# Layer-norm application moved from GpSimd to VectorE, and the transposes with their evacuations moved one step earlier in the strip pipeline of the attention/MLP phase

A Trainium2 kernel in raw Bass, reviewed for correctness before it was run.

## The reference

~~~python
import numpy as np
import jax
import jax.numpy as jnp
def _softmax(x, axis=-1):
    return jax.nn.softmax(x, axis=axis)
def _gelu(x):
    return jax.nn.gelu(x, approximate=True)
def _silu(x):
    return jax.nn.silu(x)
def _sigmoid(x):
    return jax.nn.sigmoid(x)
def _layernorm(x, axis=-1, eps=1e-05):
    m = jnp.mean(x, axis=axis, keepdims=True)
    v = jnp.var(x, axis=axis, keepdims=True)
    return (x - m) / jnp.sqrt(v + eps)
def _scatter_add(tgt, idx, src, axis=0):
    return tgt.at[idx].add(src)
def _segment_sum(src, seg, n):
    return jax.ops.segment_sum(src, seg, n)
kernel_name = 'mk_conv_seq_d2_conv_nhwc256_r2_46553b'
def setup_inputs(seed: int=0):
    np.random.seed(seed)
    _w = jnp.asarray
    def _rec_inputs():
        import jax
        import jax.numpy as jnp
        _gk = jax.random.key(seed)
        x = -0.0002091 + 1 * jax.random.normal(jax.random.fold_in(_gk, 1), (32, 56, 56, 128), jnp.float32)
        return x
    x = _rec_inputs()
    def _L0_conv_setup():
        import jax, jax.numpy as jnp
        import numpy as np
        from jax import lax
        EPS = 0.001
        CARDINALITY = 32
        DN = ('NHWC', 'HWIO', 'NHWC')
        def _bn(x, gamma, beta, mean, var):
            return (x - mean) * lax.rsqrt(var + EPS) * gamma + beta
        key = jax.random.key(seed)
        ks = jax.random.split(key, 8)
        B, H, W = (32, 56, 56)
        F = 32
        mid = 2 * F
        cout = 4 * F
        x = jax.random.normal(ks[0], (B, H, W, cout), jnp.float32)
        w1 = jax.random.normal(ks[1], (1, 1, cout, mid), jnp.float32) * 0.05
        w2 = jax.random.normal(ks[2], (3, 3, mid // CARDINALITY, mid), jnp.float32) * 0.05
        w3 = jax.random.normal(ks[3], (1, 1, mid, cout), jnp.float32) * 0.05
        def bn_params(k, c):
            k1, k2, k3, k4 = jax.random.split(k, 4)
            gamma = 1.0 + 0.1 * jax.random.normal(k1, (c,), jnp.float32)
            beta = 0.1 * jax.random.normal(k2, (c,), jnp.float32)
            mean = 0.1 * jax.random.normal(k3, (c,), jnp.float32)
            var = jax.random.uniform(k4, (c,), jnp.float32) + 0.5
            return (gamma, beta, mean, var)
        g1, b1, m1, v1 = bn_params(ks[4], mid)
        g2, b2, m2, v2 = bn_params(ks[5], mid)
        g3, b3, m3, v3 = bn_params(ks[6], cout)
        return dict(x=x, w1=w1, g1=g1, b1=b1, m1=m1, v1=v1, w2=w2, g2=g2, b2=b2, m2=m2, v2=v2, w3=w3, g3=g3, b3=b3, m3=m3, v3=v3)
    _L0_conv_all = _L0_conv_setup()
    _L0_conv_in = {k: v for k, v in _L0_conv_all.items() if k in ('w1', 'g1', 'b1', 'm1', 'v1', 'w2', 'g2', 'b2', 'm2', 'v2', 'w3', 'g3', 'b3', 'm3', 'v3')}
    del _L0_conv_all
    def _L1_conv_setup():
        import jax, jax.numpy as jnp
        import numpy as np
        WS = (7, 7)
        SS = (3, 3)
        NUM_HEADS = 8
        NEG = -1000000000.0
        def _rel_index(ws):
            Wh, Ww = ws
            ch, cw = np.meshgrid(np.arange(Wh), np.arange(Ww), indexing='ij')
            coords = np.stack([ch, cw]).reshape(2, -1)
            rel = coords[:, :, None] - coords[:, None, :]
            rel = rel.transpose(1, 2, 0).astype(np.int64)
            rel[..., 0] += Wh - 1
            rel[..., 1] += Ww - 1
            rel[..., 0] *= 2 * Ww - 1
            return rel.sum(-1)
        def _swin_mask(H, W, ws, ss):
            img = np.zeros((H, W))
            hs = (slice(0, -ws[0]), slice(-ws[0], -ss[0]), slice(-ss[0], None)) if 0 < ss[0] < ws[0] else (slice(None),)
            wsl = (slice(0, -ws[1]), slice(-ws[1], -ss[1]), slice(-ss[1], None)) if 0 < ss[1] < ws[1] else (slice(None),)
            cnt = 0
            for h in hs:
                for w in wsl:
                    img[h, w] = cnt
                    cnt += 1
            m = img.reshape(H // ws[0], ws[0], W // ws[1], ws[1]).transpose(0, 2, 1, 3).reshape(-1, ws[0] * ws[1])
            diff = m[:, None, :] - m[:, :, None]
            return np.where(diff != 0, NEG, 0.0).astype(np.float32)
        def _coords_table(ws, h_times, ws_scalar, ws_scalar2, pow_para):
            Wh, Ww = ws
            ch = jnp.arange(-(Wh - 1), Wh, dtype=jnp.float32) / max(Wh - 1, 1)
            cw = jnp.arange(-(Ww - 1), Ww, dtype=jnp.float32) / max(Ww - 1, 1)
            tab = jnp.stack(jnp.meshgrid(ch, cw, indexing='ij'), axis=-1)
            tab = tab * h_times
            tab = jnp.sign(tab) * jnp.power(jnp.abs(tab) * ws_scalar + 1e-06, pow_para) / ws_scalar2
            return tab.reshape(-1, 2)
        def _ln(x, w, b):
            mu = x.mean(-1, keepdims=True)
            var = x.var(-1, keepdims=True)
            return (x - mu) / jnp.sqrt(var + 1e-05) * w + b
        key = jax.random.key(seed)
        ks = jax.random.split(key, 8)
        B, H, W, C = (32, 56, 56, 128)
        hid = 4 * C
        s = 0.02
        return {'x': jax.random.normal(ks[0], (B, H, W, C), jnp.float32), 'norm1_w': jnp.ones((C,), jnp.float32), 'norm1_b': jnp.zeros((C,), jnp.float32), 'qkv_w': jax.random.normal(ks[1], (3 * C, C), jnp.float32) * s, 'proj_w': jax.random.normal(ks[2], (C, C), jnp.float32) * s, 'proj_b': jnp.zeros((C,), jnp.float32), 'cpb_w1': jax.random.normal(ks[3], (256, 2), jnp.float32) * s, 'cpb_b1': jnp.zeros((256,), jnp.float32), 'cpb_w2': jax.random.normal(ks[4], (NUM_HEADS, 256), jnp.float32) * s, 'h_times': jnp.asarray(2.0, jnp.float32), 'pow_para': jnp.asarray(0.0, jnp.float32), 'ws_scalar': jnp.asarray(1.0, jnp.float32), 'ws_scalar2': jnp.asarray(2.0, jnp.float32), 'norm2_w': jnp.ones((C,), jnp.float32), 'norm2_b': jnp.zeros((C,), jnp.float32), 'fc1_w': jax.random.normal(ks[5], (hid, C), jnp.float32) * s, 'fc1_b': jnp.zeros((hid,), jnp.float32), 'fc2_w': jax.random.normal(ks[6], (C, hid), jnp.float32) * s, 'fc2_b': jnp.zeros((C,), jnp.float32)}
    _L1_conv_all = _L1_conv_setup()
    _L1_conv_in = {k: v for k, v in _L1_conv_all.items() if k in ('norm1_w', 'norm1_b', 'qkv_w', 'proj_w', 'proj_b', 'cpb_w1', 'cpb_b1', 'cpb_w2', 'h_times', 'pow_para', 'ws_scalar', 'ws_scalar2', 'norm2_w', 'norm2_b', 'fc1_w', 'fc1_b', 'fc2_w', 'fc2_b')}
    del _L1_conv_all
    return {'x': x, 'L0_conv_w1': _L0_conv_in['w1'], 'L0_conv_g1': _L0_conv_in['g1'], 'L0_conv_b1': _L0_conv_in['b1'], 'L0_conv_m1': _L0_conv_in['m1'], 'L0_conv_v1': _L0_conv_in['v1'], 'L0_conv_w2': _L0_conv_in['w2'], 'L0_conv_g2': _L0_conv_in['g2'], 'L0_conv_b2': _L0_conv_in['b2'], 'L0_conv_m2': _L0_conv_in['m2'], 'L0_conv_v2': _L0_conv_in['v2'], 'L0_conv_w3': _L0_conv_in['w3'], 'L0_conv_g3': _L0_conv_in['g3'], 'L0_conv_b3': _L0_conv_in['b3'], 'L0_conv_m3': _L0_conv_in['m3'], 'L0_conv_v3': _L0_conv_in['v3'], 'L1_conv_norm1_w': _L1_conv_in['norm1_w'], 'L1_conv_norm1_b': _L1_conv_in['norm1_b'], 'L1_conv_qkv_w': _L1_conv_in['qkv_w'], 'L1_conv_proj_w': _L1_conv_in['proj_w'], 'L1_conv_proj_b': _L1_conv_in['proj_b'], 'L1_conv_cpb_w1': _L1_conv_in['cpb_w1'], 'L1_conv_cpb_b1': _L1_conv_in['cpb_b1'], 'L1_conv_cpb_w2': _L1_conv_in['cpb_w2'], 'L1_conv_h_times': _L1_conv_in['h_times'], 'L1_conv_pow_para': _L1_conv_in['pow_para'], 'L1_conv_ws_scalar': _L1_conv_in['ws_scalar'], 'L1_conv_ws_scalar2': _L1_conv_in['ws_scalar2'], 'L1_conv_norm2_w': _L1_conv_in['norm2_w'], 'L1_conv_norm2_b': _L1_conv_in['norm2_b'], 'L1_conv_fc1_w': _L1_conv_in['fc1_w'], 'L1_conv_fc1_b': _L1_conv_in['fc1_b'], 'L1_conv_fc2_w': _L1_conv_in['fc2_w'], 'L1_conv_fc2_b': _L1_conv_in['fc2_b']}
def reference(x, L0_conv_w1, L0_conv_g1, L0_conv_b1, L0_conv_m1, L0_conv_v1, L0_conv_w2, L0_conv_g2, L0_conv_b2, L0_conv_m2, L0_conv_v2, L0_conv_w3, L0_conv_g3, L0_conv_b3, L0_conv_m3, L0_conv_v3, L1_conv_norm1_w, L1_conv_norm1_b, L1_conv_qkv_w, L1_conv_proj_w, L1_conv_proj_b, L1_conv_cpb_w1, L1_conv_cpb_b1, L1_conv_cpb_w2, L1_conv_h_times, L1_conv_pow_para, L1_conv_ws_scalar, L1_conv_ws_scalar2, L1_conv_norm2_w, L1_conv_norm2_b, L1_conv_fc1_w, L1_conv_fc1_b, L1_conv_fc2_w, L1_conv_fc2_b):
    import jax
    import jax.numpy as jnp
    def _L0_conv_ref(x, w1, g1, b1, m1, v1, w2, g2, b2, m2, v2, w3, g3, b3, m3, v3):
        import jax, jax.numpy as jnp
        import numpy as np
        from jax import lax
        EPS = 0.001
        CARDINALITY = 32
        DN = ('NHWC', 'HWIO', 'NHWC')
        def _bn(x, gamma, beta, mean, var):
            return (x - mean) * lax.rsqrt(var + EPS) * gamma + beta
        h = lax.conv_general_dilated(x, w1, (1, 1), 'SAME', dimension_numbers=DN)
        h = jax.nn.relu(_bn(h, g1, b1, m1, v1))
        h = lax.conv_general_dilated(h, w2, (1, 1), 'SAME', feature_group_count=CARDINALITY, dimension_numbers=DN)
        h = jax.nn.relu(_bn(h, g2, b2, m2, v2))
        h = lax.conv_general_dilated(h, w3, (1, 1), 'SAME', dimension_numbers=DN)
        h = _bn(h, g3, b3, m3, v3)
        return jax.nn.relu(h + x)
    def _L1_conv_ref(x, norm1_w, norm1_b, qkv_w, proj_w, proj_b, cpb_w1, cpb_b1, cpb_w2, h_times, pow_para, ws_scalar, ws_scalar2, norm2_w, norm2_b, fc1_w, fc1_b, fc2_w, fc2_b):
        import jax, jax.numpy as jnp
        import numpy as np
        WS = (7, 7)
        SS = (3, 3)
        NUM_HEADS = 8
        NEG = -1000000000.0
        def _rel_index(ws):
            Wh, Ww = ws
            ch, cw = np.meshgrid(np.arange(Wh), np.arange(Ww), indexing='ij')
            coords = np.stack([ch, cw]).reshape(2, -1)
            rel = coords[:, :, None] - coords[:, None, :]
            rel = rel.transpose(1, 2, 0).astype(np.int64)
            rel[..., 0] += Wh - 1
            rel[..., 1] += Ww - 1
            rel[..., 0] *= 2 * Ww - 1
            return rel.sum(-1)
        def _swin_mask(H, W, ws, ss):
            img = np.zeros((H, W))
            hs = (slice(0, -ws[0]), slice(-ws[0], -ss[0]), slice(-ss[0], None)) if 0 < ss[0] < ws[0] else (slice(None),)
            wsl = (slice(0, -ws[1]), slice(-ws[1], -ss[1]), slice(-ss[1], None)) if 0 < ss[1] < ws[1] else (slice(None),)
            cnt = 0
            for h in hs:
                for w in wsl:
                    img[h, w] = cnt
                    cnt += 1
            m = img.reshape(H // ws[0], ws[0], W // ws[1], ws[1]).transpose(0, 2, 1, 3).reshape(-1, ws[0] * ws[1])
            diff = m[:, None, :] - m[:, :, None]
            return np.where(diff != 0, NEG, 0.0).astype(np.float32)
        def _coords_table(ws, h_times, ws_scalar, ws_scalar2, pow_para):
            Wh, Ww = ws
            ch = jnp.arange(-(Wh - 1), Wh, dtype=jnp.float32) / max(Wh - 1, 1)
            cw = jnp.arange(-(Ww - 1), Ww, dtype=jnp.float32) / max(Ww - 1, 1)
            tab = jnp.stack(jnp.meshgrid(ch, cw, indexing='ij'), axis=-1)
            tab = tab * h_times
            tab = jnp.sign(tab) * jnp.power(jnp.abs(tab) * ws_scalar + 1e-06, pow_para) / ws_scalar2
            return tab.reshape(-1, 2)
        def _ln(x, w, b):
            mu = x.mean(-1, keepdims=True)
            var = x.var(-1, keepdims=True)
            return (x - mu) / jnp.sqrt(var + 1e-05) * w + b
        B, H, W, C = x.shape
        h = NUM_HEADS
        d = C // h
        scale = d ** (-0.5)
        nWh, nWw = (H // WS[0], W // WS[1])
        nW = nWh * nWw
        N = WS[0] * WS[1]
        shortcut = x
        y = _ln(x, norm1_w, norm1_b)
        y = jnp.roll(y, (-SS[0], -SS[1]), axis=(1, 2))
        win = y.reshape(B, nWh, WS[0], nWw, WS[1], C).transpose(0, 1, 3, 2, 4, 5).reshape(B * nW, N, C)
        qkv = (win @ qkv_w.T).reshape(B * nW, N, 3, h, d).transpose(2, 0, 3, 1, 4)
        q, k, v = (qkv[0], qkv[1], qkv[2])
        attn = jnp.einsum('bhnd,bhmd->bhnm', q, k) * scale
        tab = _coords_table(WS, jax.nn.softplus(h_times), jax.nn.softplus(ws_scalar), jax.nn.softplus(ws_scalar2), jax.nn.sigmoid(pow_para))
        tb = jax.nn.relu(tab @ cpb_w1.T + cpb_b1) @ cpb_w2.T
        idx = jnp.asarray(_rel_index(WS))
        bias = tb[idx.reshape(-1)].reshape(N, N, h).transpose(2, 0, 1)
        attn = attn + bias[None]
        mask = jnp.asarray(_swin_mask(H, W, WS, SS))
        attn = attn.reshape(B, nW, h, N, N) + mask[None, :, None]
        attn = jax.nn.softmax(attn.reshape(B * nW, h, N, N), axis=-1)
        out = jnp.einsum('bhnm,bhmd->bhnd', attn, v).transpose(0, 2, 1, 3).reshape(B * nW, N, C)
        out = out @ proj_w.T + proj_b
        out = out.reshape(B, nWh, nWw, WS[0], WS[1], C).transpose(0, 1, 3, 2, 4, 5).reshape(B, H, W, C)
        out = jnp.roll(out, (SS[0], SS[1]), axis=(1, 2))
        x = shortcut + out
        z = _ln(x, norm2_w, norm2_b)
        z = jax.nn.gelu(z @ fc1_w.T + fc1_b, approximate=False) @ fc2_w.T + fc2_b
        return x + z
    def _gn(v, G=32, eps=1e-05):
        B_, H_, W_, C_ = v.shape
        g = v.reshape(B_, H_, W_, G, C_ // G)
        m = jnp.mean(g, axis=(1, 2, 4), keepdims=True)
        s = jnp.var(g, axis=(1, 2, 4), keepdims=True)
        return ((g - m) / jnp.sqrt(s + eps)).reshape(v.shape)
    def _ln_c(v, eps=1e-06):
        m = jnp.mean(v, axis=-1, keepdims=True)
        s = jnp.var(v, axis=-1, keepdims=True)
        return (v - m) / jnp.sqrt(s + eps)
    def _ln_t(v, eps=1e-05):
        m = jnp.mean(v, axis=-1, keepdims=True)
        s = jnp.var(v, axis=-1, keepdims=True)
        return (v - m) / jnp.sqrt(s + eps)
    def _to_tokens(v):
        B_, H_, W_, C_ = v.shape
        return v.reshape(B_, H_ * W_, C_)
    def _from_tokens(t, like):
        return t.reshape(like.shape)
    x = _L0_conv_ref(x, L0_conv_w1, L0_conv_g1, L0_conv_b1, L0_conv_m1, L0_conv_v1, L0_conv_w2, L0_conv_g2, L0_conv_b2, L0_conv_m2, L0_conv_v2, L0_conv_w3, L0_conv_g3, L0_conv_b3, L0_conv_m3, L0_conv_v3)
    x = _L1_conv_ref(x, L1_conv_norm1_w, L1_conv_norm1_b, L1_conv_qkv_w, L1_conv_proj_w, L1_conv_proj_b, L1_conv_cpb_w1, L1_conv_cpb_b1, L1_conv_cpb_w2, L1_conv_h_times, L1_conv_pow_para, L1_conv_ws_scalar, L1_conv_ws_scalar2, L1_conv_norm2_w, L1_conv_norm2_b, L1_conv_fc1_w, L1_conv_fc1_b, L1_conv_fc2_w, L1_conv_fc2_b)
    return x
_drawn_inputs = setup_inputs
def setup_inputs(seed=0):
    import zlib
    import numpy as np
    out = dict(_drawn_inputs(seed))
    spreads = {'L1_conv_norm1_w': (1.0, 0.6),
     'L1_conv_norm1_b': (0.0, 0.8),
     'L1_conv_proj_b': (0.0, 0.1),
     'L1_conv_cpb_b1': (0.0, 2.0),
     'L1_conv_norm2_w': (1.0, 0.6),
     'L1_conv_norm2_b': (0.0, 2.0),
     'L1_conv_fc1_b': (0.0, 0.638),
     'L1_conv_fc2_b': (0.0, 0.1)}
    factors = {'L0_conv_w1': 2.81,
     'L0_conv_g1': 8.0,
     'L0_conv_b1': 8.0,
     'L0_conv_m1': 8.0,
     'L0_conv_v1': 8.0,
     'L0_conv_g2': 8.0,
     'L0_conv_v2': 8.0,
     'L0_conv_g3': 6.162,
     'L0_conv_v3': 3.496,
     'L1_conv_qkv_w': 3.404,
     'L1_conv_proj_w': 3.391,
     'L1_conv_cpb_w1': 35.611,
     'L1_conv_cpb_w2': 48.101}
    for name, (base, spread) in spreads.items():
        noise = np.random.default_rng([zlib.crc32(name.encode()), seed]).standard_normal(out[name].shape)
        drawn = base * np.exp(spread * noise) if base else spread * noise
        out[name] = jnp.asarray(drawn.astype(out[name].dtype))
    for name, factor in factors.items():
        out[name] = (out[name] * factor).astype(out[name].dtype)
    return out
~~~

## The kernel before

This version passed the check below.

Parts that the change does not touch are left out, as marked.

~~~python
import numpy as np
from collections import namedtuple
from contextlib import ExitStack
import concourse.bass as bass
from concourse import mybir
B, H, W, C = 32, 56, 56, 128
MID = 64
TAPS = 9
HEADS, D = 8, 16
WIN, SHIFT = 7, 3
N = WIN * WIN
STRIPS = H // WIN
WINS = W // WIN
PAIRS = WINS // 2
PT = 2 * N
ST = WINS * N
NS = B * STRIPS
QUADS = 4
HID = 4 * C
HC = HID // 128
REL = (2 * WIN - 1) ** 2
CPB = 256
BN_EPS, LN_EPS = 1e-3, 1e-5
NEG = -1e9
ROWS = 8
CHUNKS = H // ROWS
CT = 2 * W
TILES = ROWS * W // CT
CHT = ROWS * W
HP = W + 2
BPAIRS = B // 2
LEAD = 4
MOVES = PAIRS + 1
def shape_constants():
# ... lines 35 to 37 left out
    grid = np.stack([np.tile(g, 2 * WIN - 1), np.repeat(g, 2 * WIN - 1)], 0)
# ... lines 39 to 55 left out
    return c
class Strip:
    def __init__(self, k, c):
        self.k, self.c = k, c
        self.fixed = isinstance(k, int)
        self.n = c if self.fixed else 2 * k + c
        self.u = c % 2
        self.half = c // 2 if self.fixed else k + c // 2
    def back(self, d):
        return Strip(self.k, self.c - d)
    def there(self):
        return not self.fixed or 0 <= self.c < NS
def wait(e, sem, value):
    if not isinstance(value, int) or value > 0:
        e.wait_ge(sem, value)
def over_strips(e, body):
    for c in range(5):
        body(Strip(0, c))
    with e.Fori(0, (NS - 6) // 2) as k:
        body(Strip(k, 5))
        body(Strip(k, 6))
    for c in range(NS - 1, NS + 3):
        body(Strip(0, c))
def over_chunks(e, step):
    for c in range(CHUNKS + 2):
        step(0, c)
    with e.Fori(1, BPAIRS) as gp:
        for c in range(CHUNKS + 2):
            step(gp, c)
PREP = ["abs", "exp", "ln", "positive", "softplus", "denominator", "sigmoid", "recip", "product", "magnitude",
        "sign", "scaled", "exponent", "power", "signed", "tab", "hidden_ps", "hidden", "table_ps", "table",
        "half", "quarter", "bn_var", "bn_rstd", "bn_scale", "bn_shift", "bn_bias",
        "b3_var", "b3_rstd", "b3_scale", "b3_shift", "b3_bias", "w3", "w2", "border", "ones", "pads"]
def program(nc, a, out):
    fp32 = mybir.dt.float32
    ALU = mybir.AluOpType
    ACT = mybir.ActivationFunctionType
    AX = mybir.AxisListType
    ctx = ExitStack()
    with ctx:
        def sb(name, shape):
            return ctx.enter_context(nc.sbuf_tensor(name, shape, fp32))
        def sem(name):
            return ctx.enter_context(nc.semaphore(name))
        x1_dram = nc.dram_tensor("x1_scratch", (B, H + SHIFT, W, C), fp32, kind="Internal").ap()
        tb_dram = nc.dram_tensor("tb_scratch", (HEADS, REL), fp32, kind="Internal").ap()
# ... lines 102 to 115 left out
        wproj = sb("wproj", [C, C])
        projb = sb("projb", [PT, C])
        ln = sb("ln", [C, 4])
        fc1 = sb("fc1", [C, HID])
        fc1b = sb("fc1b", [128, HC])
        fc2 = sb("fc2", [128, HC, C])
        fc2b = sb("fc2b", [PT, C])
        half = sb("half", [128, C])
        quarter = sb("quarter", [PT, PAIRS])
        cpbw1 = sb("cpbw1", [2, CPB])
        cpbb1 = sb("cpbb1", [128, CPB // 128])
# ... lines 127 to 139 left out
        h2 = sb("h2", [128, 2, CHT])
        x1 = sb("x1", [PT, 2, PAIRS, C])
        xn = sb("xn", [PT, PAIRS, C])
        res1 = sb("res1", [PT, 2, PAIRS, C])
        res2 = sb("res2", [PT, 2, PAIRS, C])
        st = [sb(f"stats{i}", [PT, PAIRS, 6]) for i in range(2)]
        lnp = [sb(f"lnp{i}", [PT, 10, PAIRS]) for i in range(2)]
        xt = sb("xt", [C, WINS, 2, N])
        qm = sb("qm", [C, WINS, 2, N])
# ... lines 149 to 152 left out
        pt = sb("pt", [PT, WINS, 2, 2, 64])
        rsum = sb("rsum", [128, PAIRS, HEADS])
        on = sb("on", [128, PAIRS, C])
        ot = sb("ot", [C, PAIRS, PT])
        x2 = sb("x2", [PT, PAIRS, C])
        z = sb("z", [PT, PAIRS, C])
        zt = sb("zt", [C, ST])
        g = sb("g", [128, HC, ST])
        y = sb("y", [PT, 2, PAIRS, C])
        bank = [ctx.enter_context(nc.psum_tensor(f"bank{i}", [128, 512], fp32)) for i in range(8)]
        RA, RB, RC = bank[4], bank[5:7], bank[7]
        A_JOBS = 3
        B_JOBS = 5
        SMALL = 6
        C_JOBS = 6
# ... lines 168 to 177 left out
        y_out = [sem(f"y_out{u}") for u in range(2)]
        stats = [sem(f"stats_sem{i}") for i in range(2)]
        small = [sem(f"small{i}") for i in range(2)]
        xn_sb, z_sb, res1_sb, res2_sb = sem("xn_sb"), sem("z_sb"), sem("res1_sb"), sem("res2_sb")
        a_full, a_out, c_full, c_out = sem("a_full"), sem("a_out"), sem("c_full"), sem("c_out")
        b_full = [sem(f"b_full{j}") for j in range(2)]
        b_out = [sem(f"b_out{j}") for j in range(2)]
        s_full, s_out, max_done, sub_done, exp_done = [sem(n) for n in
                                                       ("s_full", "s_out", "max_done", "sub_done", "exp_done")]
        rsum_done = sem("rsum_done")
        LOADS = []
        def b_before(t, job):
            if job == 0:
                return B_JOBS * t.n - (B_JOBS - 1)
# ... lines 192 to 198 left out
        def _(sp):
            def load(dst, src):
                LOADS.append(dst)
                sp.dma_start(dst, src).then_inc(wload, 16)
            def everywhere(name, parts, n=C):
                return bass.AP(tensor=a[name].tensor, offset=0, ap=[[0, parts], [1, n]])
# ... lines 205 to 265 left out
            with sp.Fori(0, BPAIRS - 1) as gp:
                for c in range(CHUNKS + 2):
                    if c < CHUNKS:
                        chunk_out(gp, c)
                    if c >= 2:
                        sp.wait_ge(xc_out[c - 2], (32 if c > 2 else 96) * (gp + 1))
                        chunk_in(gp + 1, c - 2)
            for c in range(CHUNKS):
                chunk_out(BPAIRS - 1, c)
            for c in range(CHUNKS):
                sp.wait_ge(xc_out[c], (32 if c else 96) * BPAIRS)
            def columns(p):
                c0 = 2 * WIN * p + SHIFT
                if p < PAIRS - 1:
                    return [(c0, 0, 2 * WIN)]
                return [(c0, 0, W - c0), (0, W - c0, 2 * WIN - (W - c0))]
# ... lines 282 to 284 left out
            def load_strip(img, s, u):
                n = STRIPS * img + s
                wait(sp, xn_sb, n - 1)
                wait(sp, res1_sb, n - 1)
                for p in range(PAIRS):
                    for c, j0, nj in columns(p):
                        sp.dma_start(x1[WIN * j0:WIN * (j0 + nj), u, p, :],
                                     block(x1_dram, img, WIN * s + SHIFT, c, nj)).then_inc(x1_in[u], 16)
            def store_strip(img, s, u, last=False):
                sp.wait_ge(c_out, C_JOBS * (STRIPS * img + s + 1))
                for p in range(PAIRS):
                    for c, j0, nj in columns(p):
                        if not last:
                            sp.dma_start(block(out, img, WIN * s + SHIFT, c, nj),
                                         y[WIN * j0:WIN * (j0 + nj), u, p, :]).then_inc(y_out[u], 16)
# ... lines 300 to 305 left out
            with sp.Fori(0, B - 1) as img:
                for s in range(STRIPS):
                    if s + LEAD < STRIPS:
                        load_strip(img, s + LEAD, s % 2)
                    else:
                        load_strip(img + 1, s + LEAD - STRIPS, s % 2)
                    store_strip(img, s, s % 2, s == STRIPS - 1)
# ... lines 313 to 319 left out
        def _(pe):
# ... lines 321 to 348 left out
            def conv2(gp, c):
                n = CHUNKS * gp + c
                pe.wait_ge(h1_sb, n + (2 if c < CHUNKS - 1 else 1))
                wait(pe, h2_sb, n)
                for t in range(TAPS):
# ... lines 354 to 367 left out
                    mm.then_inc(conv3_ps[m], 1)
            def convs(gp, c):
                if c == 0:
                    x_to_channels(gp, 0)
                if c < CHUNKS:
                    conv1(gp, c)
                if c + 1 < CHUNKS:
                    x_to_channels(gp, c + 1)
                if c >= 2:
                    conv3(gp, c - 2)
                if 1 <= c <= CHUNKS:
                    conv2(gp, c - 1)
            over_chunks(pe, convs)
            pe.wait_ge(h2_sb, CHUNKS * BPAIRS)
            pe.wait_ge(xc_summed, 2 * CHUNKS * BPAIRS)
            def to_channels(t, ring, src, full):
                for p in range(PAIRS):
                    mm = nc.tensor.transpose(ring[:, PT * p:PT * p + PT], src[:, p, :], ident[0:PT, 0:PT])
                mm.then_inc(full, 1)
            def values(t, j):
                wait(pe, b_out[j], b_before(t, 0))
                for w in range(4):
                    rows = xt[:, 4 * j + w].rearrange("c v n -> c (v n)")
                    mm = nc.tensor.matmul(RB[j][0:PT, C * w:C * w + C], rows, wqkv[:, 2 * C:3 * C],
                                          start=True, stop=True)
                mm.then_inc(b_full[j], 1)
            def project(t, i):
                wait(pe, a_out, A_JOBS * t.n + 1 + i)
                nc.tensor.matmul(RA[:, 0:ST], wqkv[:, C * i:C * i + C], xt[:, :, 0, :],
                                 start=True, stop=True).then_inc(a_full, 1)
            def scores(t):
                pe.wait_ge(a_out, A_JOBS * t.n + 3)
                wait(pe, s_out, QUADS * t.n)
                for w in range(WINS):
# ... lines 402 to 406 left out
            def probs_t(t, j):
                if j == 0:
                    pe.wait_ge(exp_done, t.n + 1)
                wait(pe, b_out[j % 2], b_before(t, 1 + j // 2))
                for v in range(2):
                    for r in range(2):
# ... lines 413 to 416 left out
            def attend(t, j):
                for i in range(2):
                    wait(pe, b_out[i], b_before(t, 3 if i == j or j == 1 else 2))
                o = RB[j][:, 0:2 * HEADS * (D + 1)].rearrange("p (k r q h d) -> p k r q h d", k=2, r=2, q=2, h=2)
                for k in range(2):
# ... lines 422 to 429 left out
            def attention_out(t):
                wait(pe, b_out[0], b_before(t, 4))
                wait(pe, b_out[1], b_before(t, 4))
                for p in range(PAIRS):
                    mm = nc.tensor.transpose(RB[0][:, 128 * p:128 * p + 128], on[:, p, :], ident[:])
                mm.then_inc(b_full[0], 1)
            def projection(t):
                wait(pe, b_out[0], b_before(t, 5))
                for p in range(PAIRS):
                    mm = nc.tensor.matmul(RB[1][0:PT, C * p:C * p + C], ot[:, p, :], wproj[:],
                                          start=True, stop=True)
                mm.then_inc(b_full[1], 1)
            def hidden(t, j):
                wait(pe, c_out, C_JOBS * t.n + 1 + j)
                nc.tensor.matmul(RC[:, 0:ST], fc1[:, 128 * j:128 * j + 128], zt[:],
                                 start=True, stop=True).then_inc(c_full, 1)
            def mlp_out(t):
                wait(pe, c_out, C_JOBS * t.n + 5)
                for p in range(PAIRS):
                    for c in range(HC):
                        mm = nc.tensor.matmul(RC[0:PT, C * p:C * p + C], g[:, c, PT * p:PT * p + PT],
                                              fc2[:, c, :], start=c == 0, stop=c == HC - 1)
                mm.then_inc(c_full, 1)
            def strips(t):
                t1, t3 = t.back(1), t.back(3)
                if t.there():
                    pe.wait_ge(xn_sb, t.n + 1)
                    wait(pe, a_out, A_JOBS * t.n)
                    to_channels(t, RA, xn, a_full)
                if t3.there():
                    pe.wait_ge(z_sb, t3.n + 1)
                    wait(pe, c_out, C_JOBS * t3.n)
                    to_channels(t3, RC, z, c_full)
                if t.there():
                    pe.wait_ge(a_out, A_JOBS * t.n + 1)
                    values(t, 0)
                    project(t, 0)
                if t3.there():
                    hidden(t3, 0)
                if t.there():
                    values(t, 1)
                    project(t, 1)
                if t3.there():
                    hidden(t3, 1)
                if t.there():
                    scores(t)
                if t1.there():
                    probs_t(t1, 0)
                if t3.there():
                    hidden(t3, 2)
                if t1.there():
                    probs_t(t1, 1)
                    probs_t(t1, 2)
                if t3.there():
                    hidden(t3, 3)
                if t1.there():
                    probs_t(t1, 3)
                    attend(t1, 0)
                    attend(t1, 1)
                if t3.there():
                    mlp_out(t3)
                if t1.there():
                    attention_out(t1)
                    projection(t1)
            over_strips(pe, strips)
        @block_.scalar
        def _(act):
            def step(name, *args, **kw):
                at(act, name)
                nc.scalar.activation(*args, **kw).then_inc(prep, 1)
            act.wait_ge(wload, 16 * len(LOADS))
            step("abs", par_abs[:, 0:3], par[:, 0:3], ACT.Abs)
            at(act, "exp")
            nc.scalar.activation(par_exp[:, 3:4], par[:, 3:4], ACT.Exp, scale=-1.0)
            nc.scalar.activation(par_exp[:, 0:3], par_abs[:, 0:3], ACT.Exp, scale=-1.0).then_inc(prep, 1)
            step("ln", par_ln[:, 0:3], par_exp[:, 0:3], ACT.Ln, bias=1.0)
            step("magnitude", t_mag[:], t_prod[:], ACT.Abs)
            step("sign", t_sign[:], t_prod[:], ACT.Sign)
            at(act, "hidden")
            for c in range(CPB // 128):
                i = nc.scalar.activation(hid[:, c, :], bank[c][:, 0:REL], ACT.Relu, bias=cpbb1[:, c:c + 1])
            i.then_inc(prep, 1)
            step("table", tb[:], bank[2][0:HEADS, 0:REL], ACT.Copy)
# ... lines 513 to 518 left out
            def h1_out(gp, c):
                act.wait_ge(conv1_ps, CHUNKS * gp + c + 1)
                nc.scalar.activation(h1[:, 1 + ROWS * c:1 + ROWS * c + ROWS, 1:1 + W],
                                     bank[2][:, 0:CHT].rearrange("p (r w) -> p r w", w=W), ACT.Relu,
                                     scale=bn_scale[:, 0:1], bias=bn_bias[:, 0:1]).then_inc(h1_sb, 1)
            def h2_out(gp, c):
                n = CHUNKS * gp + c
                act.wait_ge(conv2_ps, n + 1)
                wait(act, conv3_ps[1], n if c == 0 else CHUNKS * gp + max(c - 1, 0))
                nc.scalar.activation(h2[:, c % 2, :], bank[3][:, 0:CHT], ACT.Relu,
                                     scale=bn_scale[:, 1:2], bias=bn_bias[:, 1:2]).then_inc(h2_sb, 1)
            def relu_out(gp, c):
                n = CHUNKS * gp + c
# ... lines 532 to 545 left out
            over_chunks(act, convs)
            def xt_out(t):
                act.wait_ge(a_full, A_JOBS * t.n + 1)
                for v in range(2):
                    i = nc.scalar.activation(xt[:, :, v, :], RA[:, 0:ST].rearrange("c (w n) -> c w n", n=N),
                                             ACT.Identity, scale=ln[:, 0:1], bias=ln[:, 1:2])
                i.then_inc(a_out, 1)
            def q_out(t):
                act.wait_ge(a_full, A_JOBS * t.n + 2)
                wait(act, s_full, t.n)
                for hh in range(2):
                    i = nc.scalar.activation(qm[:, :, hh, :], RA[:, 0:ST].rearrange("c (w n) -> c w n", n=N),
                                             ACT.Identity, scale=headmask[:, hh:hh + 1])
                i.then_inc(a_out, 1)
            def k_out(t):
                act.wait_ge(a_full, A_JOBS * t.n + 3)
                nc.scalar.activation(kt[:].rearrange("c w n -> c (w n)"), RA[:, 0:ST], ACT.Copy).then_inc(a_out, 1)
            def zt_out(t):
                act.wait_ge(c_full, C_JOBS * t.n + 1)
                nc.scalar.activation(zt[:], RC[:, 0:ST], ACT.Identity, scale=ln[:, 2:3],
                                     bias=ln[:, 3:4]).then_inc(c_out, 1)
            def gelu(t, j):
                act.wait_ge(c_full, C_JOBS * t.n + 2 + j)
                nc.scalar.activation(g[:, j, :], RC[:, 0:ST], ACT.Gelu, bias=fc1b[:, j:j + 1]).then_inc(c_out, 1)
            def pt_out(t, j):
                act.wait_ge(b_full[j % 2], b_before(t, 1 + j // 2) + 1)
                nc.scalar.activation(pt[:, 2 * j:2 * j + 2, :, :, 0:N].rearrange("p v r h n -> p (v r h) n"),
                                     RB[j % 2][0:PT, 0:4 * PT].rearrange("p (b n) -> p b n", n=N),
                                     ACT.Copy).then_inc(b_out[j % 2], 1)
            def ot_out(t):
                act.wait_ge(b_full[0], b_before(t, 4) + 1)
                wait(act, b_full[1], b_before(t, 4))
                nc.scalar.activation(ot[:].rearrange("c p (v n) -> c (p v) n", v=2),
                                     RB[0][:].rearrange("c (w n) -> c w n", n=64)[:, :, 0:N],
                                     ACT.Copy).then_inc(b_out[0], 1)
            def exponentials(t):
                for r in range(2):
                    act.wait_ge(sub_done, 2 * t.n + r + 1)
                    half_sc = sc[:, t.u, r].rearrange("p w q m -> p (w q m)")
                    i = nc.scalar.activation(half_sc, half_sc, ACT.Exp)
                i.then_inc(exp_done, 1)
            def strips(t):
                t1, t3 = t.back(1), t.back(3)
                if t.there():
                    xt_out(t)
                if t3.there():
                    zt_out(t3)
                if t.there():
                    q_out(t)
                if t3.there():
                    gelu(t3, 0)
                if t.there():
                    k_out(t)
                if t3.there():
                    gelu(t3, 1)
                if t1.there():
                    pt_out(t1, 0)
                if t3.there():
                    gelu(t3, 2)
                if t1.there():
                    pt_out(t1, 1)
                    pt_out(t1, 2)
                if t3.there():
                    gelu(t3, 3)
                if t1.there():
                    pt_out(t1, 3)
                    ot_out(t1)
                if t.there():
                    exponentials(t)
            over_strips(act, strips)
        def norm_stats(i, t, src):
            for p in range(PAIRS):
                ins = nc.vector.bn_stats(st[i][:, p, :], src[:, p, :])
            ins.then_inc(stats[i], 1)
        @block_.vector
        def _(dve):
            def step(name, f, *args, **kw):
                at(dve, name)
                f(*args, **kw).then_inc(prep, 1)
            V = nc.vector
            step("positive", V.tensor_scalar, par_pos[:, 0:3], par[:, 0:3], 0.0, None, ALU.max)
            step("softplus", V.tensor_tensor, out=par_sp[:, 0:3], in0=par_pos[:, 0:3], in1=par_ln[:, 0:3], op=ALU.add)
            step("denominator", V.tensor_scalar, sig_den[:], par_exp[:, 3:4], 1.0, None, ALU.add)
            step("sigmoid", V.reciprocal, sig[:], sig_den[:])
            step("recip", V.reciprocal, ws2_recip[:], par_sp[:, 2:3])
            step("product", V.tensor_scalar, t_prod[:], coords[:], par_sp[:, 0:1], None, ALU.mult)
            step("scaled", V.tensor_scalar, t_scaled[:], t_mag[:], par_sp[:, 1:2], 1e-6, ALU.mult, ALU.add)
            step("exponent", V.tensor_copy, t_exp[:], sig[:].to_broadcast([2, REL]))
            step("signed", V.tensor_tensor, out=t_signed[:], in0=t_sign[:], in1=t_pow[:], op=ALU.mult)
            step("tab", V.tensor_scalar, tab[:], t_signed[:], ws2_recip[:], None, ALU.mult)
            at(dve, "w2")
            for t in range(TAPS):
                i = V.tensor_tensor(out=w2[:, t], in0=w2raw[:, t].unsqueeze(1).to_broadcast([128, 2, MID]),
                                    in1=groupmask[:], op=ALU.mult)
            i.then_inc(prep, 1)
            step("border", V.memset, h1[:], 0.0)
            at(dve, "ones")
            for u in range(2):
                i = V.tensor_copy(vb[:, u, :, :, D], vmask[:, :, 0].unsqueeze(1).to_broadcast([PT, WINS, HEADS]))
            i.then_inc(prep, 1)
            step("pads", V.memset, pt[:, :, :, :, N:64].rearrange("p w r h n -> p (w r h) n"), 1.0)
            dve.wait_ge(prep, len(PREP))
            def xct_out(gp, c):
                n = CHUNKS * gp + c
                dve.wait_ge(xct_ps[1], n + 1)
                wait(dve, conv1_ps, n)
                V.tensor_copy(xct[:, 1, :], bank[1][:, 0:CHT]).then_inc(xct_sb[1], 1)
            def sum_out(gp, c):
                n = CHUNKS * gp + c
                dve.wait_ge(xc_biased, n + 1)
                for m in range(2):
                    dve.wait_ge(conv3_ps[m], n + 1)
                    x_m = xc[:, c, m].rearrange("p t c -> p (t c)")
                    V.tensor_tensor(out=x_m, in0=bank[4 + m][0:CT, :], in1=x_m, op=ALU.add).then_inc(xc_summed, 1)
            def convs(gp, c):
                if c == 0:
# ... lines 662 to 664 left out
                if c >= 2:
                    sum_out(gp, c - 2)
            over_chunks(dve, convs)
            dve.wait_ge(tb_load, 16 * PT)
            for kind in range(2):
                for q in range(QUADS):
                    i = V.tensor_tensor(out=biasm[:, kind, q], in0=winmask[:, kind],
                                        in1=relb[:, q].unsqueeze(1).to_broadcast([PT, WINS, N]), op=ALU.add)
            i.then_inc(biasm_done, 1)
            dve.wait_ge(biasm_done, 1)
            def v_out(t, j):
                dve.wait_ge(b_full[j], b_before(t, 0) + 1 if t.c or not t.fixed else 1)
                V.tensor_tensor(out=vb[:, t.u, 4 * j:4 * j + 4, :, 0:D],
                                in0=RB[j][0:PT, :].rearrange("p (w h d) -> p w h d", w=4, h=HEADS),
                                in1=vmask[:].unsqueeze(1).to_broadcast([PT, 4, HEADS, D]),
                                op=ALU.mult).then_inc(b_out[j], 1)
            def biased(t):
                dve.wait_ge(s_full, t.n + 1)
                for q in range(QUADS):
                    if t.u == 0:
                        b = biasm[:, 0, q]
                    elif t.fixed:
                        b = biasm[:, int(t.n % STRIPS == STRIPS - 1), q]
                    else:
                        b = biasm[:, bass.ds((t.half % (STRIPS // 2)) // (STRIPS // 2 - 1), 1), q]
                        b = b.rearrange("p o w m -> p (o w) m")
                    V.tensor_tensor(out=sc[:, t.u, q // 2, :, q % 2, :],
                                    in0=bank[q][0:PT, 0:ST].rearrange("p (w m) -> p w m", m=N),
                                    in1=b, op=ALU.add).then_inc(s_out, 1)
            def maxima(t):
                wait(dve, sub_done, 2 * t.n)
                for r in range(2):
                    dve.wait_ge(s_out, QUADS * t.n + 2 * r + 2)
                    V.reduce_max(mx[:, r].rearrange("p w q -> p (w q)"),
                                 sc[:, t.u, r].rearrange("p w q m -> p (w q) m"), AX.X).then_inc(max_done, 1)
            def normalise(t, j):
                dve.wait_ge(b_full[j], b_before(t, 3) + 1)
                wait(dve, b_full[0], b_before(t.back(1), 5) if not (t.fixed and t.c == 0) else 0)
                o = RB[j][:, 0:2 * HEADS * (D + 1)].rearrange("p (k h d) -> p k h d", k=2, h=HEADS)
                V.reciprocal(rsum[:, 2 * j:2 * j + 2, :], o[:, :, :, D]).then_inc(rsum_done, 1)
                dve.wait_ge(rsum_done, 2 * t.n + j + 1)
                V.tensor_tensor(out=on[:, 2 * j:2 * j + 2, :].rearrange("p k (h d) -> p k h d", h=HEADS),
                                in0=o[:, :, :, 0:D],
                                in1=rsum[:, 2 * j:2 * j + 2, :].unsqueeze(3).to_broadcast([128, 2, HEADS, D]),
                                op=ALU.mult).then_inc(b_out[j], 1)
            def x1_stats(t):
                dve.wait_ge(x1_in[t.u], 16 * MOVES * (t.half + 1))
                wait(dve, xn_sb, t.n)
                norm_stats(0, t, x1[:, t.u])
            def x2_out(t):
                dve.wait_ge(b_full[1], b_before(t, 4) + 1)
                dve.wait_ge(res1_sb, t.n + 1)
                wait(dve, z_sb, t.n)
                V.tensor_tensor(out=x2[:].rearrange("p k c -> p (k c)"), in0=RB[1][0:PT, :],
                                in1=res1[:, t.u].rearrange("p k c -> p (k c)"), op=ALU.add).then_inc(b_out[1], 1)
                dve.wait_ge(b_out[1], b_before(t, 5))
                norm_stats(1, t, x2)
            def y_sum(t):
                dve.wait_ge(c_full, C_JOBS * t.n + 6)
                wait(dve, y_out[t.u], y_stored(t.u, t.half))
                dve.wait_ge(res2_sb, t.n + 1)
                V.tensor_tensor(out=y[:, t.u].rearrange("p k c -> p (k c)"), in0=RC[0:PT, :],
                                in1=res2[:, t.u].rearrange("p k c -> p (k c)"), op=ALU.add).then_inc(c_out, 1)
            x1_stats(Strip(0, 0))
            def strips(t):
                t1, t3, ahead = t.back(1), t.back(3), t.back(-1)
                if t.there():
                    v_out(t, 0)
                    v_out(t, 1)
                    biased(t)
                    maxima(t)
                if ahead.there():
                    x1_stats(ahead)
                if t1.there():
                    normalise(t1, 0)
                    normalise(t1, 1)
                if t3.there():
                    y_sum(t3)
                if t1.there():
                    x2_out(t1)
            over_strips(dve, strips)
        @block_.gpsimd
        def _(pool):
            P = nc.gpsimd
            def step(name, f, *args, **kw):
                at(pool, name)
                f(*args, **kw).then_inc(prep, 1)
            def tt(o, x, y_, op):
# ... lines 753 to 756 left out
            for n, v, shift_, rstd_, scale_, bias_, q in (
                    ("bn", bn, bn_shift, bn_rstd, bn_scale, bn_bias, bn_var),
                    ("b3", b3, b3_shift, b3_rstd, b3_scale, b3_bias, b3_var)):
                step(f"{n}_var", P.tensor_scalar, q[:], v[:, 3], BN_EPS, None, ALU.add)
                step(f"{n}_rstd", tt, rstd_[:], q[:], half[:, 0:q.shape[1]], ALU.pow)
                step(f"{n}_scale", tt, scale_[:], v[:, 0], rstd_[:], ALU.mult)
                step(f"{n}_shift", tt, shift_[:], v[:, 2], scale_[:], ALU.mult)
                step(f"{n}_bias", tt, bias_[:], v[:, 1], shift_[:], ALU.subtract)
            step("w3", tt, w3[:], w3[:], b3_scale[:], ALU.mult)
            def convs(gp, c):
                if c < CHUNKS:
                    n = CHUNKS * gp + c
                    pool.wait_ge(xct_ps[1], n + 1)
                    x_c = xc[:, c].rearrange("p m t c -> p (m t) c")
                    P.tensor_tensor(out=x_c, in0=x_c, in1=b3_bias[0:CT].unsqueeze(1).to_broadcast(
                        [CT, 2 * TILES, C]), op=ALU.add).then_inc(xc_biased, 1)
            pool.wait_ge(prep, len(PREP))
            over_chunks(pool, convs)
            def norm(i, t, src, dst, done, res, res_done, bias):
                _, mean_e, dev_e, _, mean_o, dev_o = [st[i][:, :, k] for k in range(6)]
                sum_, dif, dev, dif2, dev_eps, dif4, var, negm, rstd, shift = [lnp[i][:, k] for k in range(10)]
                pool.wait_ge(stats[i], t.n + 1)
                tt(sum_, mean_e, mean_o, ALU.add)
                tt(dif, mean_e, mean_o, ALU.subtract)
                tt(dev, dev_e, dev_o, ALU.add).then_inc(small[i], 1)
                pool.wait_ge(small[i], SMALL * t.n + 1)
                tt(dif2, dif, dif, ALU.mult)
                P.tensor_scalar(dev_eps, dev, 1.0 / C, LN_EPS, ALU.mult, ALU.add)
                tt(negm, sum_, half[0:PT, 0:PAIRS], ALU.mult).then_inc(small[i], 1)
                pool.wait_ge(small[i], SMALL * t.n + 2)
                tt(dif4, dif2, quarter[:], ALU.mult).then_inc(small[i], 1)
                pool.wait_ge(small[i], SMALL * t.n + 3)
                tt(var, dif4, dev_eps, ALU.add).then_inc(small[i], 1)
                pool.wait_ge(small[i], SMALL * t.n + 4)
                tt(rstd, var, half[0:PT, 0:PAIRS], ALU.pow).then_inc(small[i], 1)
                pool.wait_ge(small[i], SMALL * t.n + 5)
                tt(shift, negm, rstd, ALU.mult).then_inc(small[i], 1)
                pool.wait_ge(small[i], SMALL * t.n + 6)
                P.tensor_tensor(out=res, in0=src, in1=bias[:].unsqueeze(1).to_broadcast([PT, PAIRS, C]),
                                op=ALU.add).then_inc(res_done, 1)
                for p in range(PAIRS):
                    ins = P.tensor_scalar(dst[:, p, :], src[:, p, :], rstd[:, p:p + 1], shift[:, p:p + 1],
                                          ALU.mult, ALU.add)
                ins.then_inc(done, 1)
            def norm1(t):
                wait(pool, a_full, A_JOBS * (t.n - 1) + 1)
                wait(pool, b_out[1], b_before(t.back(2), 5) if not t.fixed or t.c >= 2 else 0)
                norm(0, t, x1[:, t.u], xn, xn_sb, res1[:, t.u], res1_sb, projb)
            def norm2(t):
                wait(pool, c_full, C_JOBS * (t.n - 1) + 1)
                wait(pool, c_out, C_JOBS * (t.n - 1))
                norm(1, t, x2[:], z, z_sb, res2[:, t.u], res2_sb, fc2b)
            def subtract(t):
                for r in range(2):
                    pool.wait_ge(max_done, 2 * t.n + r + 1)
                    s_r = sc[:, t.u, r].rearrange("p w q m -> p (w q) m")
                    m_r = mx[:, r].rearrange("p w q -> p (w q)").unsqueeze(2)
                    P.tensor_tensor(out=s_r, in0=s_r, in1=m_r.to_broadcast([PT, 2 * WINS, N]),
                                    op=ALU.subtract).then_inc(sub_done, 1)
            norm1(Strip(0, 0))
            def strips(t):
                t1, ahead = t.back(1), t.back(-1)
                if t.there():
                    subtract(t)
                if ahead.there():
                    norm1(ahead)
                if t1.there():
                    norm2(t1)
            over_strips(pool, strips)
_OUT = (B, H, W, C)
def kernel(**inputs):
    import concourse.bacc as bacc
    from concourse.bass_utils import run_bass_kernel_spmd as run
    def arr(name):
        return np.ascontiguousarray(inputs[name])
    arrays = {"x": arr("x")}
    for i in "123":
        for v in "gbmv":
            arrays[v + i] = arr(f"L0_conv_{v}{i}")
    arrays["w1"] = arr("L0_conv_w1").reshape(C, MID)
    arrays["w2"] = arr("L0_conv_w2").reshape(-1)
    arrays["w3"] = arr("L0_conv_w3").reshape(MID, C)
    for v in ("norm1_w", "norm1_b", "norm2_w", "norm2_b", "proj_b", "fc1_b", "fc2_b", "cpb_b1"):
# ... lines 840 to 846 left out
    handles = {n: nc.dram_tensor("in_" + n, v.shape, mybir.dt.float32, kind="ExternalInput").ap()
               for n, v in arrays.items()}
    out = nc.dram_tensor("out_x", _OUT, mybir.dt.float32, kind="ExternalOutput").ap()
# ... lines 850 to 853 left out
~~~

## The change

The change rebalances the per-strip pipeline. GpSimd keeps the small statistics arithmetic (`factors`) and the two bias-added residuals, while VectorE applies scale and shift through `x1_norm` and `x2_norm`. The TensorE transposes of `xn` and `z`, with their ScalarE evacuations, move to the end of the preceding iteration, so the next strip begins with its operands ready. An extra iteration at -1 replaces the hand-written prologue, and `exponentials` now runs ahead of `ot_out`.

~~~diff
--- before.py
+++ after.py
@@ -68,9 +68,9 @@
 def wait(e, sem, value):
     if not isinstance(value, int) or value > 0:
         e.wait_ge(sem, value)
 def over_strips(e, body):
-    for c in range(5):
+    for c in range(-1, 5):
         body(Strip(0, c))
     with e.Fori(0, (NS - 6) // 2) as k:
         body(Strip(k, 5))
         body(Strip(k, 6))
@@ -379,9 +379,9 @@
                     conv2(gp, c - 1)
             over_chunks(pe, convs)
             pe.wait_ge(h2_sb, CHUNKS * BPAIRS)
             pe.wait_ge(xc_summed, 2 * CHUNKS * BPAIRS)
-            def to_channels(t, ring, src, full):
+            def to_channels(ring, src, full):
                 for p in range(PAIRS):
                     mm = nc.tensor.transpose(ring[:, PT * p:PT * p + PT], src[:, p, :], ident[0:PT, 0:PT])
                 mm.then_inc(full, 1)
             def values(t, j):
@@ -450,17 +450,9 @@
                         mm = nc.tensor.matmul(RC[0:PT, C * p:C * p + C], g[:, c, PT * p:PT * p + PT],
                                               fc2[:, c, :], start=c == 0, stop=c == HC - 1)
                 mm.then_inc(c_full, 1)
             def strips(t):
-                t1, t3 = t.back(1), t.back(3)
-                if t.there():
-                    pe.wait_ge(xn_sb, t.n + 1)
-                    wait(pe, a_out, A_JOBS * t.n)
-                    to_channels(t, RA, xn, a_full)
-                if t3.there():
-                    pe.wait_ge(z_sb, t3.n + 1)
-                    wait(pe, c_out, C_JOBS * t3.n)
-                    to_channels(t3, RC, z, c_full)
+                ahead, t1, t2, t3 = t.back(-1), t.back(1), t.back(2), t.back(3)
                 if t.there():
                     pe.wait_ge(a_out, A_JOBS * t.n + 1)
                     values(t, 0)
                     project(t, 0)
@@ -489,9 +481,18 @@
                 if t3.there():
                     mlp_out(t3)
                 if t1.there():
                     attention_out(t1)
+                if ahead.there():
+                    pe.wait_ge(xn_sb, ahead.n + 1)
+                    wait(pe, a_out, A_JOBS * ahead.n)
+                    to_channels(RA, xn, a_full)
+                if t1.there():
                     projection(t1)
+                if t2.there():
+                    pe.wait_ge(z_sb, t2.n + 1)
+                    wait(pe, c_out, C_JOBS * t2.n)
+                    to_channels(RC, z, c_full)
             over_strips(pe, strips)
         @block_.scalar
         def _(act):
             def step(name, *args, **kw):
@@ -584,13 +585,9 @@
                     half_sc = sc[:, t.u, r].rearrange("p w q m -> p (w q m)")
                     i = nc.scalar.activation(half_sc, half_sc, ACT.Exp)
                 i.then_inc(exp_done, 1)
             def strips(t):
-                t1, t3 = t.back(1), t.back(3)
-                if t.there():
-                    xt_out(t)
-                if t3.there():
-                    zt_out(t3)
+                ahead, t1, t2, t3 = t.back(-1), t.back(1), t.back(2), t.back(3)
                 if t.there():
                     q_out(t)
                 if t3.there():
                     gelu(t3, 0)
@@ -608,11 +605,16 @@
                 if t3.there():
                     gelu(t3, 3)
                 if t1.there():
                     pt_out(t1, 3)
+                if t.there():
+                    exponentials(t)
+                if t1.there():
                     ot_out(t1)
-                if t.there():
-                    exponentials(t)
+                if ahead.there():
+                    xt_out(ahead)
+                if t2.there():
+                    zt_out(t2)
             over_strips(act, strips)
         def norm_stats(i, t, src):
             for p in range(PAIRS):
                 ins = nc.vector.bn_stats(st[i][:, p, :], src[:, p, :])
@@ -708,14 +710,26 @@
                                 in1=rsum[:, 2 * j:2 * j + 2, :].unsqueeze(3).to_broadcast([128, 2, HEADS, D]),
                                 op=ALU.mult).then_inc(b_out[j], 1)
             def x1_stats(t):
                 dve.wait_ge(x1_in[t.u], 16 * MOVES * (t.half + 1))
-                wait(dve, xn_sb, t.n)
+                wait(dve, small[0], SMALL * t.n)
                 norm_stats(0, t, x1[:, t.u])
+            def norm(i, t, src, dst, done):
+                dve.wait_ge(small[i], SMALL * t.n + SMALL)
+                for p in range(PAIRS):
+                    ins = V.tensor_scalar(dst[:, p, :], src[:, p, :], lnp[i][:, 8, p:p + 1], lnp[i][:, 9, p:p + 1],
+                                          ALU.mult, ALU.add)
+                ins.then_inc(done, 1)
+            def x1_norm(t):
+                wait(dve, a_full, A_JOBS * (t.n - 1) + 1)
+                norm(0, t, x1[:, t.u], xn, xn_sb)
+            def x2_norm(t):
+                wait(dve, c_full, C_JOBS * (t.n - 1) + 1)
+                norm(1, t, x2, z, z_sb)
             def x2_out(t):
                 dve.wait_ge(b_full[1], b_before(t, 4) + 1)
                 dve.wait_ge(res1_sb, t.n + 1)
-                wait(dve, z_sb, t.n)
+                wait(dve, res2_sb, t.n)
                 V.tensor_tensor(out=x2[:].rearrange("p k c -> p (k c)"), in0=RB[1][0:PT, :],
                                 in1=res1[:, t.u].rearrange("p k c -> p (k c)"), op=ALU.add).then_inc(b_out[1], 1)
                 dve.wait_ge(b_out[1], b_before(t, 5))
                 norm_stats(1, t, x2)
@@ -724,18 +738,23 @@
                 wait(dve, y_out[t.u], y_stored(t.u, t.half))
                 dve.wait_ge(res2_sb, t.n + 1)
                 V.tensor_tensor(out=y[:, t.u].rearrange("p k c -> p (k c)"), in0=RC[0:PT, :],
                                 in1=res2[:, t.u].rearrange("p k c -> p (k c)"), op=ALU.add).then_inc(c_out, 1)
-            x1_stats(Strip(0, 0))
             def strips(t):
-                t1, t3, ahead = t.back(1), t.back(3), t.back(-1)
+                ahead, t1, t2, t3 = t.back(-1), t.back(1), t.back(2), t.back(3)
                 if t.there():
                     v_out(t, 0)
+                if ahead.there():
+                    x1_stats(ahead)
+                if t.there():
                     v_out(t, 1)
+                if t2.there():
+                    x2_norm(t2)
+                if ahead.there():
+                    x1_norm(ahead)
+                if t.there():
                     biased(t)
                     maxima(t)
-                if ahead.there():
-                    x1_stats(ahead)
                 if t1.there():
                     normalise(t1, 0)
                     normalise(t1, 1)
                 if t3.there():
@@ -771,9 +790,9 @@
                     P.tensor_tensor(out=x_c, in0=x_c, in1=b3_bias[0:CT].unsqueeze(1).to_broadcast(
                         [CT, 2 * TILES, C]), op=ALU.add).then_inc(xc_biased, 1)
             pool.wait_ge(prep, len(PREP))
             over_chunks(pool, convs)
-            def norm(i, t, src, dst, done, res, res_done, bias):
+            def factors(i, t, x):
                 _, mean_e, dev_e, _, mean_o, dev_o = [st[i][:, :, k] for k in range(6)]
                 sum_, dif, dev, dif2, dev_eps, dif4, var, negm, rstd, shift = [lnp[i][:, k] for k in range(10)]
                 pool.wait_ge(stats[i], t.n + 1)
                 tt(sum_, mean_e, mean_o, ALU.add)
@@ -787,42 +806,42 @@
                 tt(dif4, dif2, quarter[:], ALU.mult).then_inc(small[i], 1)
                 pool.wait_ge(small[i], SMALL * t.n + 3)
                 tt(var, dif4, dev_eps, ALU.add).then_inc(small[i], 1)
                 pool.wait_ge(small[i], SMALL * t.n + 4)
+                wait(pool, x, t.n)
                 tt(rstd, var, half[0:PT, 0:PAIRS], ALU.pow).then_inc(small[i], 1)
                 pool.wait_ge(small[i], SMALL * t.n + 5)
                 tt(shift, negm, rstd, ALU.mult).then_inc(small[i], 1)
-                pool.wait_ge(small[i], SMALL * t.n + 6)
+            def add_bias(res, src, bias, done):
                 P.tensor_tensor(out=res, in0=src, in1=bias[:].unsqueeze(1).to_broadcast([PT, PAIRS, C]),
-                                op=ALU.add).then_inc(res_done, 1)
-                for p in range(PAIRS):
-                    ins = P.tensor_scalar(dst[:, p, :], src[:, p, :], rstd[:, p:p + 1], shift[:, p:p + 1],
-                                          ALU.mult, ALU.add)
-                ins.then_inc(done, 1)
-            def norm1(t):
-                wait(pool, a_full, A_JOBS * (t.n - 1) + 1)
-                wait(pool, b_out[1], b_before(t.back(2), 5) if not t.fixed or t.c >= 2 else 0)
-                norm(0, t, x1[:, t.u], xn, xn_sb, res1[:, t.u], res1_sb, projb)
-            def norm2(t):
-                wait(pool, c_full, C_JOBS * (t.n - 1) + 1)
+                                op=ALU.add).then_inc(done, 1)
+            def residual1(t):
+                pool.wait_ge(stats[0], t.n + 1)
+                wait(pool, b_out[1], b_before(t.back(2), 5) if t.back(2).there() else 0)
+                add_bias(res1[:, t.u], x1[:, t.u], projb, res1_sb)
+            def residual2(t):
+                pool.wait_ge(b_out[1], b_before(t, 5))
                 wait(pool, c_out, C_JOBS * (t.n - 1))
-                norm(1, t, x2[:], z, z_sb, res2[:, t.u], res2_sb, fc2b)
+                add_bias(res2[:, t.u], x2[:], fc2b, res2_sb)
             def subtract(t):
                 for r in range(2):
                     pool.wait_ge(max_done, 2 * t.n + r + 1)
                     s_r = sc[:, t.u, r].rearrange("p w q m -> p (w q) m")
                     m_r = mx[:, r].rearrange("p w q -> p (w q)").unsqueeze(2)
                     P.tensor_tensor(out=s_r, in0=s_r, in1=m_r.to_broadcast([PT, 2 * WINS, N]),
                                     op=ALU.subtract).then_inc(sub_done, 1)
-            norm1(Strip(0, 0))
             def strips(t):
-                t1, ahead = t.back(1), t.back(-1)
+                ahead, t2 = t.back(-1), t.back(2)
+                if t2.there():
+                    factors(1, t2, z_sb)
+                if ahead.there():
+                    factors(0, ahead, xn_sb)
+                if t2.there():
+                    residual2(t2)
                 if t.there():
                     subtract(t)
                 if ahead.there():
-                    norm1(ahead)
-                if t1.there():
-                    norm2(t1)
+                    residual1(ahead)
             over_strips(pool, strips)
 _OUT = (B, H, W, C)
 def kernel(**inputs):
     import concourse.bacc as bacc
~~~

## The check

The check is the build for the chip, then a run in the instruction-level simulator with its race detector on. The run must end, and the outputs must be finite and agree with the reference within bounds. The ways it can end:

A. it passes
B. a data race: two accesses to the same memory (SBUF, PSUM or DRAM) that nothing orders, a PSUM bank conflict among them
C. a semaphore race: a wait that different increments can meet, or an increment or clear that is not ordered with a wait and can change what the wait sees
D. deadlock or hang: instructions wait on each other for ever, whether the build finds the cycle, the simulator stops, or the run times out
E. NaN or inf turns up in an output or on the way
F. wrong values: finite, but they differ from the reference by more than the check allows
G. a read of memory that was never written or still holds another tile's data, or an access out of bounds
H. the build refuses the kernel: no space, an operand or instruction that the hardware rules do not allow, or a check of the builder such as low-precision accumulation
I. the chip stops the program with an error

## The review, before the run

**Trip coverage.** `over_strips` now runs c = -1..4, then n = 5..254 (125 trips of two), then 255..258. At c = -1 only `ahead` = strip 0 exists. `x1_stats`, `factors(0)`, `x1_norm`, `residual1`, `to_channels` and `xt_out` therefore each run once for strips 0..255. The `t2` work runs from c = 2 to 257 and the `t3` work from 3 to 258. No strip is skipped or doubled.

**lnp rows 8 and 9 (new GpSimd to VectorE path).** VectorE waits `small[i] >= SMALL * t.n + SMALL`. `factors` makes six increments: dev, negm, dif4, var, rstd, shift. Before rewriting rstd, GpSimd executes `wait(pool, x, t.n)`, so the previous norm has read both rows. Safe.

**Dropped wait for small 6n+6 on GpSimd.** GpSimd no longer reads shift. The next `factors` waits on stats. For i = 0 that follows `wait(dve, small[0], SMALL * t.n)`. For i = 1 it follows `wait(dve, res2_sb, t.n)`, and `residual2` comes after `factors(1)` in program order. `st` is covered by the same chains.

**x1.** The unchanged load waits for `xn_sb` and `res1_sb` at n-1, which covers the readers of strip n-2. `residual1` gets its data order from `stats[0]`.

**x2.** `x2_out(t)` waits for `residual2(t-1)`. `x2_norm(t-1)` is earlier on VectorE in the same iteration, and `normalise` → `attention_out` → `projection` → `b_full[1]` orders it. The read of x2 after its write keeps `dve.wait_ge(b_out[1], b_before(t, 5))`; the Trainium skill's VectorE page says program order alone would not protect that read.

**xn and z.** Writers wait `a_full >= 3(n-1)+1` and `c_full >= 6(n-1)+1`, which are the transposes of the previous strip. Readers wait on `xn_sb` and `z_sb`.

**res1 and res2.** `residual1(t)` waits for `x2_out(t-2)`. `residual2(t)` waits `c_out >= 6(n-1)`, which includes `y_sum(t-2)`. Both match the two-deep buffers.

**RA, RC, xt, zt.** `to_channels` for `ahead` waits `a_out >= 3(n+1)`, so `k_out(t)` is done. For t2 it waits `c_out >= 6*n2`, so `y_sum(t3)` is done. `xt_out(ahead)` follows that transpose, which TensorE issues after every read of `xt` by strip t. `zt_out(t2)` likewise follows all the `hidden(t3, j)` matmuls. Increments of `a_out`, `c_out`, `b_out` keep a forced order, so no wait can be met by the wrong one.

**Deadlock.** In iteration t, `x1_norm(ahead)` needs `factors(0, ahead)`. That needs `x1_stats(ahead)`, earlier on VectorE, and `factors(1, t2)`, which needs `x2_out(t2)` from iteration t-1. `exponentials(t)` needs `subtract(t)`, then `maxima(t)`, then `scores(t)`; none of these needs `ot_out(t1)`. `projection(t1)` now sits behind `xn_sb`, which VectorE produces before `normalise`. `residual1(ahead)` waits for `x2_out(t1)`, whose GpSimd input `residual2(t2)` is earlier in the same trip. Load t+1 sits behind store t-4, whose `y_sum` is in VectorE iteration t-1. No cycle.

**Tail.** At c = 257, `residual2(255)` uses `b_before(255, 5)`, the value `x2_out` already waited on in the old version.

**Operands and numerics.** The formula is unchanged. The [98,1] fp32 pointer scalars start at partition 0, as does the data.

**Least trusted place.** `attention_out` waits once on `b_out[0]` and once on `b_out[1]`, both for `b_before(t, 4)`. By reading, `normalise(t1, 1)` is ordered before the transposes of `on[:, 2:4]` and before the write of `RB[1]` in `projection`. The earlier version has the same lines and passed. For n >= 3, `mlp_out(t3)` puts 16 matmuls between `attend` and `attention_out`. For iterations 1 and 2 no matmul separates them, in either version. The change adds VectorE work before `normalise` but also delays `projection`. This place is closed by a line of code, the wait on `b_out[1]`, and not only by the earlier pass.

Chances: A 77%, B 11%, C 1%, D 4%, E 2%, F 2%, G 1%, H 1%, I 1%.

Forecast: A

## The result

The version passed the check.

## Why

The version passed, and so did the one before it. No run leaves a part of the change out, so what follows rests on reading the code.

**Rows 8 and 9 of `lnp`.** GpSimd writes `rstd` and `shift`, and VectorE now reads them. The read is ordered by `dve.wait_ge(small[i], SMALL * t.n + SMALL)`, and `factors` makes exactly six increments per strip. The overwrite is ordered by `wait(pool, x, t.n)`, where `x` is `xn_sb` or `z_sb`. Waiting for one count fewer would let VectorE read `shift` before it is written (not run).

**`x2`.** `z_sb` is now incremented by VectorE, so it no longer says anything about GpSimd's read of `x2` in `residual2`. The change therefore replaces the wait in `x2_out` by `wait(dve, res2_sb, t.n)`. Leaving the old `z_sb` line would leave no direct wait between that read and the next strip's overwrite (not run). The statistics rows are also safe: `x2_norm` of the previous strip stands earlier in the same VectorE body and waits for all six `small[1]` counts.

**`RA` and `RC`.** At trip n, `a_out` has counted `xt_out`, `q_out` and `k_out` for strips 0 to n, which is 3(n+1). That equals the wait `A_JOBS * ahead.n`. `RC` is freed by `wait(pe, c_out, C_JOBS * t2.n)`, whose last increment is `y_sum(t3)`.

**Order on ScalarE.** `xt_out(ahead)` and `zt_out(t2)` stand last, matching the transposes at the end of the TensorE body. Suppose `zt_out(t2)` had been put at the head, where `zt_out(t3)` stood before. On ScalarE it would stand before `gelu(t3, 0)`. On TensorE `hidden(t3, 1)` stands before the transpose of `z`. `zt_out` would wait for that transpose, while `hidden(t3, 1)` waited for `gelu(t3, 0)`: a deadlock (not run).

**Order on GpSimd.** `exponentials(t)` now precedes `ot_out(t1)`, so `x2_out(t1)` depends on `subtract(t)` through `exponentials(t)`, `ot_out(t1)` and `projection(t1)`. `residual1(ahead)` waits for `x2_out(t1)` and stands after `subtract(t)`, so the chain resolves. With those two exchanged, `residual1` would wait for `x2_out(t1)`, whose chain needs the `subtract(t)` standing behind it (not run).

**First and last trips.** The added trip c = -1 runs only the `ahead` work for strip 0. Waits such as `A_JOBS * (t.n - 1) + 1` are negative there, and `wait` skips them. At c = 257 `residual2(255)` still runs, and `y_sum(255)` follows at 258.

**Not settled.** `attention_out` waits on `b_out[0]` and on `b_out[1]`, both for `b_before(t, 4)`. By the printed lines, the wait on `b_out[1]` makes the transposes of `on[:, 2:4]`, and `projection`'s write of `RB[1]`, wait for `normalise(t, 1)`. Both versions have these lines and both passed. Lines inside `b_before` are left out.

## On a chip

By the printed code, `normalise(t, 1)` reads `RB[1]` and writes `on[:, 2:4]`, and the wait on `b_out[1]` holds back the TensorE accesses of `attention_out` and `projection`. The Trainium skill's PSUM page says that overlapping TensorE and VectorE accesses to one bank and quadrant raise a collision error and can return wrong data. No chip run is shown.

## The review in hindsight

The forecast was right. What decided it was counting each wait against its increments and then placing the moved calls in each engine's program order, with `a_out >= 3(n+1)` as the clearest case.

The deadlock paragraph has a real gap. It checks that `exponentials(t)` does not need `ot_out(t1)`, but not the reverse edge that the swap creates. `ot_out(t1)` now waits behind `exponentials(t)`, so `residual1(ahead)` depends on `subtract(t)` by way of `x2_out(t1)`. The review names only `residual2(t2)` as that chain's GpSimd input. The order of `subtract(t)` and `residual1(ahead)` in the body closes the point, but the review did not say so.

It was right that a line of code, the wait on `b_out[1]`, closes the place named as least trusted, besides the earlier pass.

## What to carry to other kernels

When work moves to another engine, list every wait on the semaphore it increments and ask which engine's accesses that wait used to cover; a wait such as `z_sb` can keep its count and lose its meaning. When calls are reordered on one engine, follow the new program-order edges in both directions through the other engines' bodies before calling it free of deadlock. A pass with the race detector on does not supply an order that the code lacks, so record accesses that no printed wait separates.
